# A change to a kernel

A Trainium2 kernel in raw Bass. Each change is traced through the code before it is run; then its result is given, and at the end why.

## The inputs

From the reference program:

~~~python
kernel_name = 'mk_decoder_preln_d1_seqx_r4_4fed4c'
~~~

The reference program's inputs, by name, type and shape:

~~~text
x: float32 [16, 128, 256]
ctx_1024: float32 [16, 128, 256]
L0_attn_mu0: float32 [256]
L0_attn_Wx0: float32 [160, 256]
L0_attn_Wx2: float32 [256, 160]
L0_attn_x_bias: float32 [5, 256]
L0_attn_rW: float32 [128, 256]
L0_attn_wA: float32 [64, 256]
L0_attn_wB: float32 [128, 64]
L0_attn_wb: float32 [128]
L0_attn_kW: float32 [128, 256]
L0_attn_vW: float32 [256, 256]
L0_attn_gA: float32 [64, 256]
L0_attn_gB: float32 [256, 64]
L0_attn_gb: float32 [256]
L0_attn_bonus: float32 [4, 32]
L0_attn_ln_g: float32 [256]
L0_attn_ln_b: float32 [256]
L0_attn_oW: float32 [256, 256]
L0_xattn_Wq: float32 [1024, 256]
L0_xattn_bq: float32 [1024]
L0_xattn_Wk: float32 [1024, 256]
L0_xattn_bk: float32 [1024]
L0_xattn_Wv: float32 [1024, 256]
L0_xattn_bv: float32 [1024]
L0_xattn_Wo: float32 [256, 1024]
L0_xattn_bo: float32 [256]
L0_ffn_router_prob: float32 [4, 512, 4]
L0_ffn_norm_w: float32 [256]
L0_ffn_norm_b: float32 [256]
L0_ffn_q_w: float32 [256, 256]
L0_ffn_q_b: float32 [256]
L0_ffn_k_w: float32 [256, 256]
L0_ffn_k_b: float32 [256]
L0_ffn_v_w: float32 [256, 256]
L0_ffn_v_b: float32 [256]
L0_ffn_o_w: float32 [256, 256]
L0_ffn_o_b: float32 [256]
~~~

## The kernel

This version passes the check below. Parts that the changes do not touch are left out, as marked.

~~~python
from contextlib import ExitStack
import concourse.bass as bass
from concourse import mybir
F32 = mybir.dt.float32
I32 = mybir.dt.int32
ALU = mybir.AluOpType
ACT = mybir.ActivationFunctionType
AX_X = mybir.AxisListType.X
P = 128
B = 16
D = 256
KT = D // P
# ... lines 13 to 15 left out
NMIX, PLR, GLR = 5, 32, 64
# ... lines 17 to 24 stand in the diff
PAIRS = 4
NG = SB * J // PAIRS
NE, NH_C = 4, 8
NTE = P // NE
DH_C = D // NH_C
WIDTH = [D >> e for e in range(NE)]
# ... lines 31 to 33 left out
        self.sem, self.lag, self.per = sem, lag, per
    def now(self, step, k=None):
        return (step - self.lag) * self.per + (self.per if k is None else k)
    def before(self, step):
        return (step - self.lag) * self.per
def decoder_layer(nc, a, out):
    ctx = ExitStack()
    with ctx:
        def sb(name, shape, dt=F32):
            return ctx.enter_context(nc.sbuf_tensor(name, shape, dt))
        def psum(name, shape):
            return ctx.enter_context(nc.psum_tensor(name, shape, F32))
        def sig(name, lag, per=1):
            return Signal(ctx.enter_context(nc.semaphore(name)), lag, per)
        w_x0 = sb("w_x0", [P, KT, NMIX * PLR])
        w_mix = sb("w_mix", [P, NMIX, D])
# ... lines 50 to 57 left out
        x_bias = sb("x_bias", [P, NMIX, KT])
        wb = sb("wb", [P, 1])
        bonus = sb("bonus", [P, 1])
        gb_bc = sb("gb_bc", [P, VD])
# ... lines 62 to 80 left out
        ob_valid = sb("ob_valid", [P, D])
# ... lines 82 to 90 stand in the diff
        a_xn = sb("a_xn", [P, D])
        a_xT = sb("a_xT", [P, KT, P + 1])
        delta = sb("delta", [P, KT, P])
        z0 = sb("z0", [P, KT, P])
        xx = sb("xx", [P, 2, P])
        mix = sb("mix", [P, NMIX, KT, P])
# ... lines 97 to 113 stand in the diff
        ctxT = sb("ctxT", [P, KT, P])
# ... lines 115 to 117 left out
        q_blk = sb("q_blk", [P, SB, J, PAR, H])
        k_st = sb("k_st", [P, SB, J, H])
# ... lines 120 to 141 left out
        pA = psum("pA", [P, 2, 512])
        pC = psum("pC", [P, 2, 512])
# ... lines 144 to 150 stand in the diff
        x_kept = sig("x_kept", A)
# ... lines 152 to 158 stand in the diff
        rk_ready = sig("rk_ready", A); v_ready = sig("v_ready", A)
# ... lines 160 to 170 stand in the diff
        ctx_loaded = sig("ctx_loaded", Bl, 16)
# ... lines 172 to 198 left out
        norm_a, norm_of_b, norm_c, norm_d, norm_o = (Norm(*x) for x in (
            ("norm_a", N, 3), ("norm_of_b", Bl, 3), ("norm_c", C, 3), ("norm_d", C, 4), ("norm_o", A, 4)))
        block = ctx.enter_context(nc.Block())
        def wait_apart(engine, *waits):
            waits = [(sem, value if isinstance(value, int) else engine.to_reg(value)) for sem, value in waits]
            engine.wait_ge(x_loaded.sem, 16)
            for sem, value in waits:
                engine.wait_ge(sem, value)
        def run(engine, body, computes=True):
            in_batch = lambda step: [lag <= step < B + lag for lag in (LAG_N, LAG_A, LAG_B, LAG_C)]
            for step in range(LAG_C + 1):
# ... lines 210 to 216 stand in the diff
                body(step, *in_batch(step))
            with engine.Fori(LAG_C + 1, B) as step:
# ... lines 219 to 238 left out
        weights_bc = [
# ... lines 240 to 250 left out
            (vb_bc[:], a["v_b"].to_broadcast([P, D])),
# ... lines 252 to 263 stand in the diff
                for dst, src in weights_bc:
                    sp.dma_start(dst, src).then_inc(loaded_bc.sem, 16)
            def body(it, in_n, in_a, in_b, in_c):
                if in_b:
                    sp.wait_ge(kb_summed.sem, kb_summed.before(it))
                    sp.dma_start(ctxT[:], a["ctxT"][it - LAG_B].rearrange("(k p) t -> p k t", p=P)).then_inc(ctx_loaded.sem, 16)
                if in_n:
                    sp.wait_ge(a_normed.sem, a_normed.before(it))
# ... lines 272 to 289 left out
        def _(pool):
            for t in zero_fill:
                nc.gpsimd.memset(t if isinstance(t, bass.AP) else t[:], 0.0).then_inc(zeroed.sem, 1)
            pool.wait_ge(zeroed.sem, len(zero_fill))
            count = [0]
            def step_(ins):
                count[0] += 1
                ins.then_inc(made.sem, 1)
# ... lines 298 to 312 stand in the diff
                step_(nc.gpsimd.affine_select(out=m, in_=m, compare_op=ALU.is_ge, fill=0.0, base=0,
                                              pattern=[[-2 * s, n], [0, s]], channel_multiplier=1))
# ... lines 315 to 331 stand in the diff
                for r in range(NEWTON):
                    steps = ((n.t, n.y, n.y, ALU.mult), (n.t, n.t, n.v, ALU.mult),
                             (n.t, three_halves, n.t, ALU.subtract), (n.y, n.y, n.t, ALU.mult))
                    for k, (o, p0, p1, op) in enumerate(steps):
# ... lines 336 to 338 left out
            def body(it, in_n, in_a, in_b, in_c):
# ... lines 340 to 346 left out
                if in_a:
                    pool.wait_ge(edec_ready.sem, edec_ready.before(it))
                    wait_apart(pool, (c_parts.sem, c_parts.now(it)))
                    for l, src, c in ((1, c_ex, 1), (1, c_ex, 3), (0, c_rest, 1), (0, c_ex, 2)):
                        nc.gpsimd.tensor_copy(decay[:, l, c * CHUNK:(c + 1) * CHUNK],
                                              src[:, c * CHUNK:(c + 1) * CHUNK]).then_inc(decay_pool.sem, 1)
                if in_a:
                    last_mix = slice(NMIX - 1, NMIX)
                    pool.wait_ge(mix_ready.sem, mix_ready.now(it))
                    pool.wait_ge(delta_ready.sem, delta_ready.now(it))
                    nc.gpsimd.tensor_tensor(ud[:, last_mix], mix[:, last_mix], delta[:].unsqueeze(1), ALU.mult).then_inc(ud_last.sem, 1)
                    pool.wait_ge(ud_last.sem, ud_last.now(it))
                    pool.wait_ge(v_summed.sem, v_summed.before(it))
# ... lines 360 to 368 stand in the diff
                    pool.wait_ge(k_moved.sem, k_moved.now(it))
                    nc.gpsimd.tensor_tensor(k_st[:], k_st[:], bk[:].unsqueeze(1).unsqueeze(1).to_broadcast([P, SB, J, H]),
                                            ALU.add).then_inc(kb_ready.sem, 1)
                if in_a:
                    nc.gpsimd.tensor_tensor(f_k[:, 2:NL], edec[:, 2:NL], kT[:].unsqueeze(1).to_broadcast([P, NL - 2, P]),
                                            ALU.mult).then_inc(fk_ready.sem, 1)
# ... lines 375 to 397 left out
        def _(pe):
            mm = nc.tensor.matmul
# ... lines 400 to 403 left out
            def project(out_, lhs, rhs, n=KT):
                for k in range(n):
                    last = mm(out_, lhs(k), rhs(k), start=(k == 0), stop=(k == n - 1))
                return last
            def b_project(bank, w, rhs, c0, c1):
# ... lines 409 to 424 stand in the diff
                    s, jh = g // 2, g % 2
                    last = mm(pB[:, 1, g * 64:(g + 1) * 64], q_blk[:, s, jh * PAIRS:(jh + 1) * PAIRS, :, :],
                              k_st[:, s, jh * PAIRS:(jh + 1) * PAIRS, :], start=True, stop=True)
# ... lines 428 to 440 left out
            def body(it, in_n, in_a, in_b, in_c):
# ... lines 442 to 449 left out
                if in_a:
                    pe.wait_ge(z0_ready.sem, z0_ready.now(it))
                    project(pA[:, 1, 0:P], lambda k: w_x0[:, k, 0:P], lambda k: z0[:, k, :])
                    project(pA[0:PLR, 1, P:2 * P], lambda k: w_x0[:, k, P:P + PLR], lambda k: z0[:, k, :])\
                        .then_inc(xx_summed.sem, 1)
                if in_b:
# ... lines 456 to 463 stand in the diff
                    if not isinstance(it, int) or it > LAG_C:
                        pe.wait_ge(ocT_ready.sem, ocT_ready.before(it))
                    turn(pC[:, 1, :], b_xn, b_turned)
# ... lines 467 to 475 stand in the diff
                    b_project(1, w_kb, ctx_of, 4, 8).then_inc(kb_summed.sem, 1)
                if in_a:
                    pe.wait_ge(w1_ready.sem, w1_ready.now(it))
                    mm(pA[:, 1, 3 * P:4 * P], w_wgb[0:GLR, 0:KD], wg[0:GLR, :], start=True, stop=True)\
# ... lines 480 to 510 left out
                if in_a:
                    pe.wait_ge(g1_ready.sem, g1_ready.now(it))
                    pe.wait_ge(v_ready.sem, v_ready.now(it))
# ... lines 514 to 531 stand in the diff
                    pe.wait_ge(vc_ready.sem, vc_ready.now(it))
                    for m in range(KT):
# ... lines 534 to 551 stand in the diff
                    pe.wait_ge(vg_moved.sem, vg_moved.now(it))
                    b_values(0, NG).then_inc(ob_summed.sem, 1)
                if in_c:
                    pe.wait_ge(sc_exp.sem, sc_exp.now(it))
                    for h in range(NH_C):
                        last = nc.tensor.transpose(pC[:, h // 4, (h % 4) * P:(h % 4 + 1) * P], c_e[:, h, :], ident[:])
# ... lines 558 to 584 left out
        def _(act):
            go = nc.scalar.activation
            def valid(dst, src, scale, bias):
                for k in range(KT):
                    e0 = 0
                    while e0 < NE and WIDTH[e0] > k * P:
                        rows = min(P, WIDTH[e0] - k * P)
# ... lines 592 to 598 left out
                        else:
                            last = go(dst[0:rows, k, cols], psl, ACT.Identity, scale=scale[0:rows, k:k + 1],
                                      bias=bias[0:rows, k:k + 1])
                        e0 = e1
                return last
            def k_spread(it):
                act.wait_ge(kb_summed.sem, kb_summed.now(it))
                act.wait_ge(s_summed.sem, s_summed.before(it))
                for hh in range(2):
                    for par in range(PAR):
                        src = pB[hh * DH:(hh + 1) * DH, 1, :].rearrange("p (c r q g) -> p g r q c", c=H // 2, r=PAIRS, q=PAR)
# ... lines 610 to 623 stand in the diff
                    act.wait_ge(a_turned.sem, a_turned.now(it))
# ... lines 625 to 627 left out
                    go(a_xT[:, :, 1:P + 1], pA[:, 0, 0:2 * P].rearrange("p (k t) -> p k t", k=KT), ACT.Copy)\
                        .then_inc(a_xT_ready.sem, 1)
# ... lines 630 to 637 stand in the diff
                    go(b_xT[:], pC[:, 1, 0:2 * P].rearrange("p (k t) -> p k t", k=KT), ACT.Copy)\
                        .then_inc(b_xT_ready.sem, 1)
                    act.wait_ge(vb_summed.sem, vb_summed.now(it))
# ... lines 641 to 647 stand in the diff
                    act.wait_ge(x1_ready.sem, x1_ready.before(it))
                    act.wait_ge(x_loaded.sem, x_loaded.before(it))
                    go(x_keep[:], x_in[:], ACT.Copy).then_inc(x_kept.sem, 1)
                    act.wait_ge(w_summed.sem, w_summed.now(it))
                    act.wait_ge(c_parts.sem, c_parts.before(it))
                    go(nw[:], pA[:, 1, 3 * P:4 * P], ACT.Exp, bias=wb[:, 0:1]).then_inc(w_exp.sem, 1)
                if in_b:
                    k_spread(it)
                if in_c:
                    act.wait_ge(c_turned.sem, c_turned.now(it))
# ... lines 658 to 670 stand in the diff
                    act.wait_ge(fq_ready.sem, fq_ready.before(it))
# ... lines 672 to 678 stand in the diff
                    act.wait_ge(qk_summed.sem, qk_summed.now(it))
                    for m in range(KT):
                        go(q_c[:, m, :], pC[:, 1, m * P:(m + 1) * P], ACT.Identity,
                           bias=qb_c[:, m:m + 1]).then_inc(qc_ready.sem, 1)
                    for m in range(KT):
                        for h in range(4):
                            rows = slice(h * DH_C, (h + 1) * DH_C)
                            last = go(k_blk[rows, m, h, :], pC[rows, 1, 256 + m * P:256 + (m + 1) * P], ACT.Identity,
                                      bias=kb_c[rows, m:m + 1])
                    last.then_inc(kc_ready.sem, 1)
                if in_a:
                    act.wait_ge(g_ready.sem, g_ready.now(it))
                    act.wait_ge(g_times.sem, g_times.before(it))
                    go(g_t[:], g_a[:], ACT.Tanh, scale=0.5).then_inc(g_tanh.sem, 1)
                if in_b:
                    act.wait_ge(s_summed.sem, s_summed.now(it))
                    act.wait_ge(s_shift.sem, s_shift.before(it))
                    for pair in range(PAIRS):
                        rows = slice(pair * 32, (pair + 1) * 32)
                        last = go(s_d[rows, :, :],
# ... lines 699 to 704 stand in the diff
                    go(s_e[:], s_sh[:], ACT.Exp).then_inc(s_exp.sem, 1)
                if in_c:
                    act.wait_ge(sc_nmax.sem, sc_nmax.now(it))
                    act.wait_ge(sc_recip.sem, sc_recip.before(it))
                    for h in range(NH_C):
                        last = go(c_e[:, h, :], pC[:, h // 4, (h % 4) * P:(h % 4 + 1) * P], ACT.Exp,
                                  scale=float(D) ** -0.5, bias=c_nm[:, h:h + 1], accum_out=c_sum[:, h:h + 1])
# ... lines 712 to 729 left out
        def _(dve):
# ... lines 731 to 733 left out
            def statistics(it, norms):
                for n, src in norms:
                    v.bn_stats(n.st[:], src[:]).then_inc(n.stats.sem, 1)
                for n, src in norms:
                    wait_apart(dve, (n.stats.sem, n.stats.now(it)))
                    v.bn_aggr(n.mv[:], n.st[:]).then_inc(n.aggr.sem, 1)
                for n, src in norms:
                    dve.wait_ge(n.aggr.sem, n.aggr.now(it))
                    v.tensor_scalar(n.v[:], n.mv[:, 1:2], EPS, 0.5, ALU.add, ALU.mult).then_inc(n.var_eps.sem, 1)
                for n, src in norms:
                    dve.wait_ge(n.var_eps.sem, n.var_eps.now(it))
                    v.tensor_scalar(n.bits[:], n.v[:].bitcast(I32), 1, None, ALU.logical_shift_right).then_inc(n.halved.sem, 1)
                for n, src in norms:
                    dve.wait_ge(n.halved.sem, n.halved.now(it))
                    v.tensor_scalar(n.y[:].bitcast(I32), n.bits[:], -1.0, RSQRT_BITS, ALU.mult, ALU.add).then_inc(n.guessed.sem, 1)
# ... lines 749 to 762 left out
            def normalise(it, src, dst, n, normed):
                dve.wait_ge(n.newton.sem, n.newton.now(it))
                v.tensor_scalar(dst[:], src[:], n.mv[:, 0:1], n.y[:, 0:1], ALU.subtract, ALU.mult).then_inc(normed.sem, 1)
            def q_spread(it, half):
                dve.wait_ge(qb_summed.sem, qb_summed.now(it, half + 1))
                c0, c1 = half * H // 4, (half + 1) * H // 4
                for hh in range(2):
                    rows = slice(hh * DH, (hh + 1) * DH)
                    for par in range(PAR):
                        src = pB[rows, 0, c0 * P:c1 * P].rearrange("p (c s q j) -> p s q j c", c=H // 4, s=SB, q=PAR)[:, :, par]
                        dst = q_blk[par * DH:(par + 1) * DH, :, :, par, 2 * c0 + hh:2 * c1:2]
                        bias = bq[rows, c0:c1].unsqueeze(1).unsqueeze(1).to_broadcast([DH, SB, J, H // 4])
                        last = v.tensor_tensor(dst, src, bias, ALU.add)
                last.then_inc(qb_ready.sem, 1)
            def shifted_mixes(it, r, i0, n):
                dve.wait_ge(mix_ready.sem, mix_ready.now(it, r + 1))
                d_b = delta[:].unsqueeze(1).to_broadcast([P, n, KT, P])
                v.tensor_tensor(ud[:, i0:i0 + n], mix[:, i0:i0 + n], d_b, ALU.mult).then_inc(ud_ready.sem, 1)
# ... lines 781 to 795 stand in the diff
                    dve.wait_ge(ud_last.sem, ud_last.before(it))
                    v.tensor_tensor(delta[:], a_xT[:, :, 0:P], a_xT[:, :, 1:P + 1], ALU.subtract).then_inc(delta_ready.sem, 1)
                    dve.wait_ge(delta_ready.sem, delta_ready.now(it))
                    dve.wait_ge(xx_summed.sem, xx_summed.before(it))
                    for k in range(KT):
                        v.scalar_tensor_tensor(z0[:, k, :], delta[:, k, :], mu0[:, k:k + 1], a_xT[:, k, 1:P + 1],
                                               ALU.mult, ALU.add).then_inc(z0_ready.sem, 1)
# ... lines 803 to 834 left out
                if in_a:
# ... lines 836 to 844 left out
                    for l in range(2, NL):
# ... lines 846 to 848 left out
                        ref = view(c_in[:])[:, :, 0, s - 1:s].to_broadcast([P, n, s])
                        v.tensor_tensor(view(decay[:, l, :])[:, :, 1, :], view(c_ex[:])[:, :, 1, :], ref, ALU.subtract)
                        v.tensor_tensor(view(decay[:, l, :])[:, :, 0, :], ref, view(c_in[:])[:, :, 0, :], ALU.subtract)\
                            .then_inc(decay_dve.sem, 2 if l > 2 else 1)
                if in_b:
# ... lines 854 to 859 stand in the diff
                        n = P // (2 * s)
# ... lines 861 to 868 stand in the diff
                    dve.wait_ge(edec_ready.sem, edec_ready.now(it))
                    for l in range(2, NL):
                        s = HALVES[l]
                        n = P // (2 * s)
# ... lines 873 to 894 stand in the diff
                    dve.wait_ge(s_max.sem, s_max.now(it))
# ... lines 896 to 902 stand in the diff
                    v.reduce_max(c_mx[:], pC[:].rearrange("p b (h k) -> p (b h) k", k=P), AX_X).then_inc(sc_max.sem, 1)
# ... lines 904 to 910 stand in the diff
# ... lines 911 to 914 left out
                    v.tensor_tensor(s_rm[:], s_r[:].unsqueeze(2).to_broadcast([P, NG, PAR]),
                                    par_mask[:].unsqueeze(1).to_broadcast([P, NG, PAR]), ALU.mult).then_inc(s_scale.sem, 1)
# ... lines 917 to 926 stand in the diff
                    for pair in range(PAIRS):
                        rows = slice(pair * 32, (pair + 1) * 32)
                        last = v.transpose(p_T[rows, :, pair, :, :].rearrange("p g a h -> p g (a h)"),
# ... lines 930 to 944 stand in the diff
# ... lines 945 to 947 left out
# ... lines 948 to 953 stand in the diff
# ... lines 954 to 957 left out
# ... lines 958 to 964 stand in the diff
                    dve.wait_ge(o_scaled.sem, o_scaled.now(it))
                    dve.wait_ge(o_turned.sem, o_turned.before(it))
                    v.tensor_tensor(o_f[:], o_g[:], gate_b[:], ALU.add).then_inc(o_final.sem, 1)
# ... lines 968 to 979 left out
                if in_c:
                    dve.wait_ge(yc_summed.sem, yc_summed.now(it))
                    dve.wait_ge(res_begun.sem, res_begun.now(it))
                    for e in range(NE):
                        rows = slice(e * NTE, (e + 1) * NTE)
# ... lines 985 to 995 left out
    row = lambda t: con(t.reshape(1, -1))
# ... lines 997 to 1022 left out
~~~

## The check

Each version is built for the chip and then run in the instruction-level simulator with its race detector on. The run must end, and the outputs must be finite and agree with the reference within bounds. A version can fail by a data race, a semaphore race, a deadlock, NaN or inf, wrong values, a read of memory that it has not written, or a refusal by the build. The simulator fills memory that was never written with NaN and refuses most reads of bytes that still belong to an earlier tile.

## Change 1, to the kernel above

~~~diff
--- before.py
+++ after.py
@@ -17,8 +17,9 @@
 KD, VD, NH_A = 128, 256, 4
 DK_A, DV_A = KD // NH_A, VD // NH_A
 CHUNK = 32
-HALVES = [64, 32, 16, 8, 4, 2, 1]
+HALVES = [64, 32, 16, 8, 4, 2]
 NL = len(HALVES)
+NCOPY = 2
 H, DH = 16, 64
 HD = H * DH
 SB, PAR, J = 8, 2, 8
@@ -82,9 +83,11 @@
         ident = sb("ident", [P, P])
         zeros = sb("zeros", [P, P])
         three_halves = sb("three_halves", [P, 1])
-        level_mask = sb("level_mask", [P, NL, NH_A, P // 2], I32)
-        head_ones = sb("head_ones", [P, NH_A])
+        level_mask = sb("level_mask", [P, NL - NCOPY, NH_A, P // 2], I32)
+        near_mask = sb("near_mask", [P, NH_A, P], I32)
+        ub_q = sb("ub_q", [P, P]); ub_k = sb("ub_k", [P, P])
         par_mask = sb("par_mask", [P, PAR])
+        slot_mask = sb("slot_mask", [P, 2])
         chunk_keep = sb("chunk_keep", [P, P])
         x_in = sb("x_in", [P, D])
         x_keep = sb("x_keep", [P, D])
@@ -97,17 +100,16 @@
         ud = sb("ud", [P, NMIX, KT, P])
         xv = sb("xv", [P, NMIX, KT, P])
         wg = sb("wg", [P, P])
-        qT = sb("qT", [P, P]); kT = sb("kT", [P, P])
+        kT = sb("kT", [P, P])
         v_a = sb("v_a", [P, VD])
         g_a = sb("g_a", [P, VD]); g_t = sb("g_t", [P, VD]); g_gt = sb("g_gt", [P, VD])
         gate = sb("gate", [P, VD]); gate_g = sb("gate_g", [P, VD]); gate_b = sb("gate_b", [P, VD])
         nw = sb("nw", [P, P]); c_in = sb("c_in", [P, P]); c_ex = sb("c_ex", [P, P]); c_rest = sb("c_rest", [P, P])
         decay = sb("decay", [P, NL, P]); edec = sb("edec", [P, NL, P])
-        q_blkA = sb("q_blkA", [P, NH_A, P])
-        f_q = sb("f_q", [P, NL, NH_A, P // 2]); f_k = sb("f_k", [P, NL, P])
-        quk = sb("quk", [P, P]); dterm = sb("dterm", [P, NH_A])
+        q_blkA = sb("q_blkA", [P, 2, P])
+        f_q = sb("f_q", [P, NL, 2, P // 2]); f_k = sb("f_k", [P, NL, P])
+        n_q = sb("n_q", [P, 2, P]); n_k = sb("n_k", [P, P])
         attT = sb("attT", [P, NH_A, P])
-        dv = sb("dv", [P, VD]); o_a = sb("o_a", [P, VD])
         o_n = sb("o_n", [P, VD]); o_g = sb("o_g", [P, VD]); o_f = sb("o_f", [P, VD])
         o_T = sb("o_T", [P, KT, P])
         x1 = sb("x1", [P, D])
@@ -144,7 +146,7 @@
         pB = psum("pB", [P, 2, 1024])
         loaded_a = sig("loaded_a", 0); loaded_bc = sig("loaded_bc", 0); ln_halved = sig("ln_halved", 0)
         zeroed = sig("zeroed", 0); zeroed_bc = sig("zeroed_bc", 0); made = sig("made", 0)
-        MADE = 7 + NL * (3 + NH_A) + PAR * (3 + PAIRS)
+        MADE = 6 + (NL - NCOPY) * (3 + NH_A) + 3 + NH_A + PAR * (3 + PAIRS) + 2 * (3 + 2)
         N, A, Bl, C = LAG_N, LAG_A, LAG_B, LAG_C
         x_loaded = sig("x_loaded", N, 16)
         a_normed = sig("a_normed", N)
@@ -152,7 +154,7 @@
         a_turned = sig("a_turned", A); a_xT_ready = sig("a_xT_ready", A)
         delta_ready = sig("delta_ready", A); z0_ready = sig("z0_ready", A, 2)
         xx_summed = sig("xx_summed", A); xx_ready = sig("xx_ready", A, 2)
-        mix_summed = sig("mix_summed", A, 3); mix_ready = sig("mix_ready", A, 3)
+        mix_summed = sig("mix_summed", A, 2); mix_ready = sig("mix_ready", A, 3)
         ud_ready = sig("ud_ready", A, 2); xv_ready = sig("xv_ready", A, 2); ud_last = sig("ud_last", A); xv_last = sig("xv_last", A)
         rk_summed = sig("rk_summed", A); v_summed = sig("v_summed", A); w1_summed = sig("w1_summed", A); w1_ready = sig("w1_ready", A); g1_ready = sig("g1_ready", A)
         w_summed = sig("w_summed", A); g_summed = sig("g_summed", A)
@@ -160,11 +162,10 @@
         w_exp = sig("w_exp", A); g_ready = sig("g_ready", A); g_tanh = sig("g_tanh", A); g_times = sig("g_times", A)
         gate_ready = sig("gate_ready", A); gates_ready = sig("gates_ready", A, 2)
         c_in_ready = sig("c_in_ready", A); c_parts = sig("c_parts", A, 2)
-        decay_dve = sig("decay_dve", A, 12); decay_pool = sig("decay_pool", A, 4)
-        edec_ready = sig("edec_ready", A); fq_ready = sig("fq_ready", A, NL); fk_ready = sig("fk_ready", A, 2)
-        quk_ready = sig("quk_ready", A); att_summed = sig("att_summed", A, 4); att_kept = sig("att_kept", A, NL)
-        dterm_ready = sig("dterm_ready", A); dv_ready = sig("dv_ready", A)
-        oa_summed = sig("oa_summed", A); oa_ready = sig("oa_ready", A)
+        decay_dve = sig("decay_dve", A, 10); decay_pool = sig("decay_pool", A, 4)
+        edec_ready = sig("edec_ready", A); fq_ready = sig("fq_ready", A, 1 + NL); fk_ready = sig("fk_ready", A, 3)
+        att_summed = sig("att_summed", A, 2); att_copied = sig("att_copied", A); att_kept = sig("att_kept", A, 1 + NL - NCOPY)
+        oa_summed = sig("oa_summed", A)
         o_normed = sig("o_normed", A)
         o_scaled = sig("o_scaled", A); o_final = sig("o_final", A); o_turned = sig("o_turned", A); oT_ready = sig("oT_ready", A)
         ya_summed = sig("ya_summed", A); x1_ready = sig("x1_ready", A)
@@ -210,7 +211,7 @@
                 if step == LAG_A and computes:
                     engine.wait_ge(loaded_a.sem, 16 * len(weights_a))
                     engine.wait_ge(made.sem, MADE)
-                    engine.wait_ge(ln_halved.sem, 2)
+                    engine.wait_ge(ln_halved.sem, 4)
                 if step == LAG_B and computes:
                     engine.wait_ge(loaded_bc.sem, 16 * len(weights_bc))
                     engine.wait_ge(zeroed_bc.sem, len(zero_fill_bc))
@@ -252,12 +253,11 @@
         ]
         weights_bc += [(ob_valid[e * NTE:(e + 1) * NTE, 0:WIDTH[e]], a["o_b"][:, 0:WIDTH[e]].to_broadcast([NTE, WIDTH[e]]))
                        for e in range(NE)]
-        zero_fill = [w_mix[:, 0:NMIX - 1, :], ident, a_xT, zeros, head_ones, par_mask, attT, q_blkA]
+        zero_fill = [ident, a_xT, zeros, par_mask, slot_mask, attT]
         zero_fill_bc = [ob_valid, q_blk, p_T, c_xT, k_blk, c_oT]
         @block.sync
         def _(sp):
             def load_weights():
-                sp.wait_ge(zeroed.sem, 1)
                 for dst, src in weights_a:
                     sp.dma_start(dst, src).then_inc(loaded_a.sem, 16)
                 sp.wait_ge(zeroed_bc.sem, len(zero_fill_bc))
@@ -298,15 +298,13 @@
                 pool.wait_ge(made.sem, count[0])
             step_(nc.gpsimd.affine_select(out=ident[:], in_=ident[:], compare_op=ALU.not_equal, fill=1.0, base=0,
                                           pattern=[[-1, P]], channel_multiplier=1))
-            step_(nc.gpsimd.memset(head_ones[:], 1.0))
-            step_(nc.gpsimd.affine_select(out=head_ones[:], in_=head_ones[:], compare_op=ALU.is_ge, fill=0.0, base=0,
-                                          pattern=[[-DK_A, NH_A]], channel_multiplier=1))
-            step_(nc.gpsimd.affine_select(out=head_ones[:], in_=head_ones[:], compare_op=ALU.is_ge, fill=0.0,
-                                          base=DK_A - 1, pattern=[[DK_A, NH_A]], channel_multiplier=-1))
+            step_(nc.gpsimd.memset(ub_q[:], 1.0))
+            step_(nc.gpsimd.memset(ub_k[:], 1.0))
             step_(nc.gpsimd.memset(three_halves[:], 1.5))
             step_(nc.gpsimd.memset(chunk_keep[:], 1.0))
             step_(nc.gpsimd.memset(chunk_keep[:].rearrange("p (c t) -> p c t", t=CHUNK)[:, :, 0:1], 0.0))
-            for l, s in enumerate(HALVES):
+            for l in range(NCOPY, NL):
+                s = HALVES[l]
                 m = zeros[:, 0:P // 2].rearrange("p (b r) -> p b r", r=s)
                 n = P // (2 * s)
                 step_(nc.gpsimd.memset(zeros[:, 0:P // 2], 1.0))
@@ -315,17 +313,25 @@
                 step_(nc.gpsimd.affine_select(out=m, in_=m, compare_op=ALU.is_ge, fill=0.0, base=s - 1,
                                               pattern=[[2 * s, n], [0, s]], channel_multiplier=-1))
                 for h in range(NH_A):
-                    step_(nc.gpsimd.tensor_copy(level_mask[:, l, h, :], zeros[:, 0:P // 2]))
-            for par in range(PAR):
-                m = zeros[:, 0:PAIRS]
+                    step_(nc.gpsimd.tensor_copy(level_mask[:, l - NCOPY, h, :], zeros[:, 0:P // 2]))
+            pairs_of = zeros[:].rearrange("p (b r) -> p b r", r=2)
+            step_(nc.gpsimd.memset(zeros[:], 1.0))
+            step_(nc.gpsimd.affine_select(out=pairs_of, in_=pairs_of, compare_op=ALU.is_ge, fill=0.0, base=0,
+                                          pattern=[[-2, P // 2], [0, 2]], channel_multiplier=1))
+            step_(nc.gpsimd.affine_select(out=zeros[:], in_=zeros[:], compare_op=ALU.is_ge, fill=0.0, base=0,
+                                          pattern=[[1, P]], channel_multiplier=-1))
+            for h in range(NH_A):
+                step_(nc.gpsimd.tensor_copy(near_mask[:, h, :], zeros[:]))
+            for mask, u, width in ((par_mask, 0, H), (par_mask, 1, H), (slot_mask, 0, DK_A), (slot_mask, 1, DK_A)):
+                n = P // (2 * width)
+                m = zeros[:, 0:n]
                 step_(nc.gpsimd.memset(m, 1.0))
-                step_(nc.gpsimd.affine_select(out=m, in_=m, compare_op=ALU.is_ge, fill=0.0, base=-par * H,
-                                              pattern=[[-PAR * H, PAIRS]], channel_multiplier=1))
-                step_(nc.gpsimd.affine_select(out=m, in_=m, compare_op=ALU.is_ge, fill=0.0, base=par * H + H - 1,
-                                              pattern=[[PAR * H, PAIRS]], channel_multiplier=-1))
-                for pair in range(PAIRS):
-                    step_(nc.gpsimd.tensor_tensor(par_mask[:, par:par + 1], par_mask[:, par:par + 1],
-                                                  m[:, pair:pair + 1], ALU.add))
+                step_(nc.gpsimd.affine_select(out=m, in_=m, compare_op=ALU.is_ge, fill=0.0, base=-u * width,
+                                              pattern=[[-2 * width, n]], channel_multiplier=1))
+                step_(nc.gpsimd.affine_select(out=m, in_=m, compare_op=ALU.is_ge, fill=0.0, base=u * width + width - 1,
+                                              pattern=[[2 * width, n]], channel_multiplier=-1))
+                for b in range(n):
+                    step_(nc.gpsimd.tensor_tensor(mask[:, u:u + 1], mask[:, u:u + 1], m[:, b:b + 1], ALU.add))
             assert count[0] == MADE
             def rstd_of(it, n):
                 pool.wait_ge(n.guessed.sem, n.guessed.now(it))
@@ -360,9 +366,10 @@
                     nc.gpsimd.tensor_tensor(xv[:, last_mix], ud[:, last_mix], a_xT[:, :, 1:P + 1].unsqueeze(1), ALU.add)\
                         .then_inc(xv_last.sem, 1)
                 if in_a:
-                    pool.wait_ge(edec_ready.sem, edec_ready.now(it))
                     pool.wait_ge(rk_ready.sem, rk_ready.now(it))
                     pool.wait_ge(att_summed.sem, att_summed.before(it))
+                    nc.gpsimd.tensor_tensor(n_k[:], kT[:], ub_k[:], ALU.mult).then_inc(fk_ready.sem, 1)
+                    pool.wait_ge(edec_ready.sem, edec_ready.now(it))
                     nc.gpsimd.tensor_tensor(f_k[:, 0:2], edec[:, 0:2], kT[:].unsqueeze(1).to_broadcast([P, 2, P]),
                                             ALU.mult).then_inc(fk_ready.sem, 1)
                 if in_b:
@@ -409,16 +416,24 @@
                 for c in range(c0, c1):
                     last = project(pB[:, bank, c * P:(c + 1) * P], lambda k: w[:, k, c * P:(c + 1) * P], rhs)
                 return last
-            def mixes(r, bank, which):
-                for n, i in enumerate(which):
-                    for k in range(KT):
-                        rows, t = (slice(0, P), 0) if i < NMIX - 1 else (slice(0, PLR), 1)
-                        last = mm(pA[:, bank, (n * KT + k) * P:(n * KT + k + 1) * P], w_mix[rows, i, k * P:(k + 1) * P],
-                                  xx[rows, t, :], start=True, stop=True)
+            def mixes(which):
+                for k in range(KT):
+                    for i in which:
+                        r = i % (NMIX - 1)
+                        t, c = i // (NMIX - 1), (r // 2 * KT + k) * P
+                        rows = slice(r * PLR, (r + 1) * PLR)
+                        last = mm(pA[:, r % 2, c:c + P], w_mix[rows, i, k * P:(k + 1) * P], xx[rows, t, :], start=True, stop=True)
                 last.then_inc(mix_summed.sem, 1)
-            def levels(bank, which):
+            def near():
+                for u in range(2):
+                    rows = slice(u * 64, (u + 1) * 64)
+                    last = mm(pA[:, u, 0:256], n_k[rows, :], n_q[rows, :, :], start=True, stop=True)
+                return last
+            def levels(at, which):
                 for n, l in enumerate(which):
-                    last = mm(pA[:, bank, n * 256:(n + 1) * 256], f_k[:, l, :], f_q[:, l, :, :], start=True, stop=True)
+                    for u in range(2):
+                        rows = slice(u * 64, (u + 1) * 64)
+                        last = mm(pA[:, u, at + n * P:at + (n + 1) * P], f_k[rows, l, :], f_q[rows, l, :, :], start=True, stop=True)
                 return last
             def b_scores(g0, g1):
                 for g in range(g0, g1):
@@ -456,8 +471,7 @@
                     mm(pB[:, 0, 512:1024], ctx_of(0), w_vb[:, 0, 512:1024], start=True, stop=False)
                 if in_a:
                     pe.wait_ge(xx_ready.sem, xx_ready.now(it))
-                    mixes(0, 0, (0, 1))
-                    mixes(1, 1, (2, 3))
+                    mixes((0, 1, 2, 3))
                 if in_b:
                     mm(pB[:, 0, 512:1024], ctx_of(1), w_vb[:, 1, 512:1024], start=False, stop=True).then_inc(vb_summed.sem, 1)
                     pe.wait_ge(b_normed.sem, b_normed.now(it))
@@ -467,9 +481,8 @@
                     pe.wait_ge(x2_ready.sem, x2_ready.before(it))
                     b_project(1, w_kb, ctx_of, 0, 4)
                 if in_a:
-                    pe.wait_ge(mix_ready.sem, mix_ready.now(it, 1))
-                    mixes(2, 0, (4,))
                     pe.wait_ge(mix_ready.sem, mix_ready.now(it, 2))
+                    mixes((4,))
                     pe.wait_ge(xv_ready.sem, xv_ready.now(it, 1))
                     project(pA[0:GLR, 1, 2 * P:3 * P], lambda k: w_wa[:, k, :], lambda k: xv[:, 1, k, :]).then_inc(w1_summed.sem, 1)
                 if in_b:
@@ -514,18 +527,15 @@
                     mm(pA[:, 1, VD:2 * VD], wg[GLR:P, :], w_wgb[GLR:P, :], start=True, stop=True)\
                         .then_inc(g_summed.sem, 1)
                     pe.wait_ge(rk_ready.sem, rk_ready.now(it))
-                    pe.wait_ge(fk_ready.sem, fk_ready.now(it, 1))
-                    pe.wait_ge(fq_ready.sem, fq_ready.now(it, 2))
-                    levels(0, (0, 1)).then_inc(att_summed.sem, 1)
+                    pe.wait_ge(g_ready.sem, g_ready.now(it))
+                    pe.wait_ge(fk_ready.sem, fk_ready.now(it, 2))
+                    pe.wait_ge(fq_ready.sem, fq_ready.now(it, 1 + NCOPY))
+                    near()
+                    levels(256, (0, 1)).then_inc(att_summed.sem, 1)
                 if in_b:
                     pe.wait_ge(kb_ready.sem, kb_ready.now(it))
                     pe.wait_ge(qb_ready.sem, qb_ready.now(it))
                     b_scores(0, NG).then_inc(s_summed.sem, 1)
-                if in_a:
-                    pe.wait_ge(g_ready.sem, g_ready.now(it))
-                    pe.wait_ge(fk_ready.sem, fk_ready.now(it))
-                    pe.wait_ge(fq_ready.sem, fq_ready.now(it, 4))
-                    levels(1, (2, 3)).then_inc(att_summed.sem, 1)
                 if in_c:
                     pe.wait_ge(qc_ready.sem, qc_ready.now(it))
                     pe.wait_ge(kc_ready.sem, kc_ready.now(it))
@@ -534,18 +544,17 @@
                         last = mm(pC[:, m, :], q_c[:, m, :], k_blk[:, m, :, :], start=True, stop=True)
                     last.then_inc(sc_summed.sem, 1)
                 if in_a:
+                    pe.wait_ge(fk_ready.sem, fk_ready.now(it))
                     pe.wait_ge(fq_ready.sem, fq_ready.now(it))
-                    pe.wait_ge(att_kept.sem, att_kept.now(it, 2))
-                    levels(0, (4, 5)).then_inc(att_summed.sem, 1)
-                    pe.wait_ge(att_kept.sem, att_kept.now(it, 4))
-                    pe.wait_ge(quk_ready.sem, quk_ready.now(it))
-                    levels(1, (6,))
-                    mm(pA[:, 1, 256:256 + NH_A], quk[:], head_ones[:], start=True, stop=True).then_inc(att_summed.sem, 1)
+                    pe.wait_ge(att_kept.sem, att_kept.now(it, 1))
+                    levels(0, (2, 3, 4, 5)).then_inc(att_summed.sem, 1)
                 if in_a:
                     pe.wait_ge(att_kept.sem, att_kept.now(it))
                     for h in range(NH_A):
-                        last = mm(pA[:, 0, h * DV_A:(h + 1) * DV_A], attT[:, h, :], v_a[:, h * DV_A:(h + 1) * DV_A],
-                                  start=True, stop=True)
+                        for half in range(2):
+                            rows = slice(half * 64, (half + 1) * 64)
+                            last = mm(pA[rows, 0, h * DV_A:(h + 1) * DV_A], attT[:, h, rows], v_a[:, h * DV_A:(h + 1) * DV_A],
+                                      start=True, stop=True)
                     last.then_inc(oa_summed.sem, 1)
                 if in_b:
                     pe.wait_ge(p_turned.sem, p_turned.now(it))
@@ -610,14 +619,14 @@
                         dst = k_st[par * DH:(par + 1) * DH].rearrange("p s (j r) h -> p (s j) r h", r=PAIRS)
                         last = go(dst[:, :, :, hh::2], src[:, :, :, par], ACT.Copy)
                 last.then_inc(k_moved.sem, 1)
-            def mix_out(it, r, bank, which):
-                act.wait_ge(mix_summed.sem, mix_summed.now(it, r + 1))
+            def mix_out(it, r, which):
+                act.wait_ge(mix_summed.sem, mix_summed.now(it, r))
                 act.wait_ge(ud_ready.sem, ud_ready.before(it))
                 act.wait_ge(ud_last.sem, ud_last.before(it))
-                for n, i in enumerate(which):
+                for i in which:
                     for k in range(KT):
-                        last = go(mix[:, i, k, :], pA[:, bank, (n * KT + k) * P:(n * KT + k + 1) * P], ACT.Identity,
-                                  bias=x_bias[:, i, k:k + 1])
+                        c = (i % (NMIX - 1) // 2 * KT + k) * P
+                        last = go(mix[:, i, k, :], pA[:, i % (NMIX - 1) % 2, c:c + P], ACT.Identity, bias=x_bias[:, i, k:k + 1])
                 last.then_inc(mix_ready.sem, 1)
             def body(it, in_n, in_a, in_b, in_c):
                 if in_a:
@@ -630,8 +639,8 @@
                     act.wait_ge(xx_summed.sem, xx_summed.now(it))
                     go(xx[:, 0, :], pA[:, 1, 0:P], ACT.Tanh).then_inc(xx_ready.sem, 1)
                     go(xx[0:PLR, 1, :], pA[0:PLR, 1, P:2 * P], ACT.Tanh).then_inc(xx_ready.sem, 1)
-                    mix_out(it, 0, 0, (0, 1))
-                    mix_out(it, 1, 1, (2, 3))
+                    mix_out(it, 1, (0, 1))
+                    mix_out(it, 1, (2, 3))
                 if in_b:
                     act.wait_ge(b_turned.sem, b_turned.now(it))
                     act.wait_ge(qb_summed.sem, qb_summed.before(it))
@@ -641,7 +650,7 @@
                     act.wait_ge(vb_ready.sem, vb_ready.before(it))
                     go(v_raw[:], pB[:, 0, :], ACT.Copy).then_inc(v_out.sem, 1)
                 if in_a:
-                    mix_out(it, 2, 0, (4,))
+                    mix_out(it, 2, (4,))
                     act.wait_ge(w1_summed.sem, w1_summed.now(it))
                     act.wait_ge(g_summed.sem, g_summed.before(it))
                     go(wg[0:GLR, :], pA[0:GLR, 1, 2 * P:3 * P], ACT.Tanh).then_inc(w1_ready.sem, 1)
@@ -658,13 +667,10 @@
                     valid(c_xT, pC[:, 0, :], norm_w, norm_b).then_inc(c_xT_ready.sem, 1)
                 if in_a:
                     act.wait_ge(rk_summed.sem, rk_summed.now(it))
-                    act.wait_ge(quk_ready.sem, quk_ready.before(it))
                     act.wait_ge(fq_ready.sem, fq_ready.before(it))
                     act.wait_ge(fk_ready.sem, fk_ready.before(it))
-                    go(qT[:], pA[:, 0, 0:P], ACT.Copy)
-                    for h in range(NH_A):
-                        rows = slice(h * DK_A, (h + 1) * DK_A)
-                        go(q_blkA[rows, h, :], pA[rows, 0, 0:P], ACT.Copy)
+                    for slot in range(2):
+                        go(q_blkA[:, slot, :], pA[:, 0, 0:P], ACT.Identity, scale=slot_mask[:, slot:slot + 1])
                     go(kT[:], pA[:, 0, P:2 * P], ACT.Copy).then_inc(rk_ready.sem, 1)
                     act.wait_ge(decay_dve.sem, decay_dve.now(it))
                     act.wait_ge(decay_pool.sem, decay_pool.now(it))
@@ -672,7 +678,6 @@
                     go(edec[:], decay[:], ACT.Exp, scale=-1.0).then_inc(edec_ready.sem, 1)
                     act.wait_ge(v_summed.sem, v_summed.now(it))
                     act.wait_ge(oa_summed.sem, oa_summed.before(it))
-                    act.wait_ge(dv_ready.sem, dv_ready.before(it))
                     go(v_a[:], pA[:, 1, 0:VD], ACT.Copy).then_inc(v_ready.sem, 1)
                     go(wg[GLR:P, :], pA[GLR:P, 1, 2 * P:3 * P], ACT.Tanh).then_inc(g1_ready.sem, 1)
                 if in_c:
@@ -699,6 +704,16 @@
                                   pB[rows, 1, :].rearrange("p (g q h) -> p g q h", q=PAIRS, h=H)[:, :, pair, :],
                                   ACT.Copy, scale=float(DH) ** -0.5)
                     last.then_inc(s_dense.sem, 1)
+                if in_a:
+                    act.wait_ge(att_summed.sem, att_summed.now(it, 1))
+                    act.wait_ge(oa_summed.sem, oa_summed.before(it))
+                    for l, rows in ((0, slice(0, 64)), (1, slice(0, 32)), (1, slice(64, 96))):
+                        s = HALVES[l]
+                        n = rows.start // (2 * s)
+                        src = pA[rows, :, 256 + l * P:256 + (l + 1) * P].rearrange("p u (a t) -> p u a t", a=2)[:, :, :, n * s:(n + 1) * s]
+                        dst = attT[rows, :, (2 * n + 1) * s:(2 * n + 2) * s].rearrange("p (u a) t -> p u a t", u=2)
+                        last = go(dst, src, ACT.Copy)
+                    last.then_inc(att_copied.sem, 1)
                 if in_b:
                     act.wait_ge(s_shift.sem, s_shift.now(it))
                     act.wait_ge(p_masked.sem, p_masked.before(it))
@@ -781,15 +796,20 @@
                 x_b = a_xT[:, :, 1:P + 1].unsqueeze(1).to_broadcast([P, n, KT, P])
                 dve.wait_ge(ud_ready.sem, ud_ready.now(it, r + 1))
                 v.tensor_tensor(xv[:, i0:i0 + n], ud[:, i0:i0 + n], x_b, ALU.add).then_inc(xv_ready.sem, 1)
+            def keep_near(it):
+                dve.wait_ge(att_copied.sem, att_copied.now(it))
+                v.copy_predicated(attT[:].rearrange("p (u a) t -> p u a t", u=2), near_mask[:].rearrange("p (u a) t -> p u a t", u=2),
+                                  pA[:, :, 0:256].rearrange("p u (a t) -> p u a t", a=2)).then_inc(att_kept.sem, 1)
             def keep(it, which):
                 for l in which:
                     s = HALVES[l]
-                    if l:
-                        wait_apart(dve, (att_kept.sem, att_kept.now(it, l)))
-                    heads = lambda t: t.rearrange("p h (n s) -> p h n s", s=s)
-                    upper = attT[:].rearrange("p h (n u s) -> p h n u s", u=2, s=s)[:, :, :, 1, :]
-                    src = pA[:, (l // 2) % 2, (l % 2) * 256:(l % 2 + 1) * 256].rearrange("p (h n s) -> p h n s", h=NH_A, s=s)
-                    v.copy_predicated(upper, heads(level_mask[:, l, :, :]), src).then_inc(att_kept.sem, 1)
+                    wait_apart(dve, (att_kept.sem, att_kept.now(it, l - NCOPY + 1)))
+                    for u in range(2):
+                        heads = lambda t: t.rearrange("p h (n s) -> p h n s", s=s)
+                        upper = attT[:, 2 * u:2 * u + 2].rearrange("p h (n u s) -> p h n u s", u=2, s=s)[:, :, :, 1, :]
+                        src = pA[:, u, (l - NCOPY) * P:(l - NCOPY + 1) * P].rearrange("p (h n s) -> p h n s", h=2, s=s)
+                        last = v.copy_predicated(upper, heads(level_mask[:, l - NCOPY, 2 * u:2 * u + 2, :]), src)
+                    last.then_inc(att_kept.sem, 1)
             def body(it, in_n, in_a, in_b, in_c):
                 if in_a:
                     dve.wait_ge(a_xT_ready.sem, a_xT_ready.now(it))
@@ -854,6 +874,9 @@
                     dve.wait_ge(s_summed.sem, s_summed.before(it))
                     q_spread(it, 0)
                 if in_a:
+                    dve.wait_ge(rk_ready.sem, rk_ready.now(it))
+                    dve.wait_ge(att_summed.sem, att_summed.before(it))
+                    v.tensor_tensor(n_q[:], q_blkA[:], ub_q[:].unsqueeze(1).to_broadcast([P, 2, P]), ALU.mult).then_inc(fq_ready.sem, 1)
                     dve.wait_ge(edec_ready.sem, edec_ready.now(it))
                     for l in range(0, 2):
                         s = HALVES[l]
@@ -861,8 +884,12 @@
                         upper = lambda t: t.rearrange("p h (n u s) -> p h n u s", u=2, s=s)[:, :, :, 1, :]
                         e_b = edec[:, l, :].rearrange("p (n u s) -> p n u s", u=2, s=s)[:, :, 1, :]
                         v.tensor_tensor(f_q[:, l, :, :].rearrange("p h (n s) -> p h n s", s=s),
-                                        e_b.unsqueeze(1).to_broadcast([P, NH_A, n, s]), upper(q_blkA[:]), ALU.mult)\
+                                        e_b.unsqueeze(1).to_broadcast([P, 2, n, s]), upper(q_blkA[:]), ALU.mult)\
                             .then_inc(fq_ready.sem, 1)
+                if in_a:
+                    dve.wait_ge(g_summed.sem, g_summed.now(it))
+                    dve.wait_ge(gate_ready.sem, gate_ready.before(it))
+                    v.tensor_tensor(g_a[:], pA[:, 1, VD:2 * VD], gb_bc[:], ALU.add).then_inc(g_ready.sem, 1)
                 if in_b:
                     q_spread(it, 1)
                 if in_a:
@@ -873,22 +900,15 @@
                         upper = lambda t: t.rearrange("p h (n u s) -> p h n u s", u=2, s=s)[:, :, :, 1, :]
                         e_b = edec[:, l, :].rearrange("p (n u s) -> p n u s", u=2, s=s)[:, :, 1, :]
                         v.tensor_tensor(f_q[:, l, :, :].rearrange("p h (n s) -> p h n s", s=s),
-                                        e_b.unsqueeze(1).to_broadcast([P, NH_A, n, s]), upper(q_blkA[:]), ALU.mult)\
+                                        e_b.unsqueeze(1).to_broadcast([P, 2, n, s]), upper(q_blkA[:]), ALU.mult)\
                             .then_inc(fq_ready.sem, 1)
-                if in_a:
-                    dve.wait_ge(g_summed.sem, g_summed.now(it))
-                    dve.wait_ge(gate_ready.sem, gate_ready.before(it))
-                    v.tensor_tensor(g_a[:], pA[:, 1, VD:2 * VD], gb_bc[:], ALU.add).then_inc(g_ready.sem, 1)
                 if in_c:
                     dve.wait_ge(vc_summed.sem, vc_summed.now(it))
                     dve.wait_ge(oc_summed.sem, oc_summed.before(it))
                     v.tensor_tensor(v_c[:], pC[:, 0, 256:512], vb_bc[:], ALU.add).then_inc(vc_ready.sem, 1)
                 if in_a:
-                    dve.wait_ge(rk_ready.sem, rk_ready.now(it))
-                    dve.wait_ge(att_summed.sem, att_summed.before(it))
-                    v.scalar_tensor_tensor(quk[:], qT[:], bonus[:, 0:1], kT[:], ALU.mult, ALU.mult).then_inc(quk_ready.sem, 1)
                     wait_apart(dve, (att_summed.sem, att_summed.now(it, 1)), (oa_summed.sem, oa_summed.before(it)))
-                    keep(it, (0, 1))
+                    keep_near(it)
                 if in_b:
                     dve.wait_ge(s_dense.sem, s_dense.now(it))
                     v.reduce_max(s_mx[:], s_d[:], AX_X).then_inc(s_max.sem, 1)
@@ -896,7 +916,7 @@
                     v.tensor_tensor(s_sh[:], s_d[:], s_mx[:].unsqueeze(2).to_broadcast([P, NG, H]), ALU.subtract)\
                         .then_inc(s_shift.sem, 1)
                 if in_a:
-                    wait_apart(dve, (att_summed.sem, att_summed.now(it, 2)))
+                    wait_apart(dve, (att_summed.sem, att_summed.now(it)))
                     keep(it, (2, 3))
                 if in_c:
                     dve.wait_ge(sc_summed.sem, sc_summed.now(it))
@@ -904,7 +924,6 @@
                     dve.wait_ge(sc_max.sem, sc_max.now(it))
                     v.tensor_scalar(c_nm[:], c_mx[:], -float(D) ** -0.5, None, ALU.mult).then_inc(sc_nmax.sem, 1)
                 if in_a:
-                    wait_apart(dve, (att_summed.sem, att_summed.now(it, 3)))
                     keep(it, (4, 5))
                 if in_b:
                     dve.wait_ge(s_exp.sem, s_exp.now(it))
@@ -917,10 +936,6 @@
                     dve.wait_ge(s_scale.sem, s_scale.now(it))
                     v.tensor_tensor(p_m[:], s_e[:].unsqueeze(2).to_broadcast([P, NG, PAR, H]),
                                     s_rm[:].unsqueeze(3).to_broadcast([P, NG, PAR, H]), ALU.mult).then_inc(p_masked.sem, 1)
-                if in_a:
-                    wait_apart(dve, (att_summed.sem, att_summed.now(it, 4)))
-                    keep(it, (6,))
-                    v.tensor_copy(dterm[:], pA[:, 1, 256:256 + NH_A]).then_inc(dterm_ready.sem, 1)
                 if in_b:
                     dve.wait_ge(p_masked.sem, p_masked.now(it))
                     dve.wait_ge(ob_summed.sem, ob_summed.before(it))
@@ -930,15 +945,8 @@
                                            p_m[rows].rearrange("p g a h -> p g (a h)"))
                     last.then_inc(p_turned.sem, 1)
                 if in_a:
-                    dve.wait_ge(dterm_ready.sem, dterm_ready.now(it))
-                    dve.wait_ge(v_ready.sem, v_ready.now(it))
-                    v.tensor_tensor(dv[:].rearrange("p (h d) -> p h d", h=NH_A), v_a[:].rearrange("p (h d) -> p h d", h=NH_A),
-                                    dterm[:].unsqueeze(2).to_broadcast([P, NH_A, DV_A]), ALU.mult).then_inc(dv_ready.sem, 1)
                     dve.wait_ge(oa_summed.sem, oa_summed.now(it))
-                    dve.wait_ge(dv_ready.sem, dv_ready.now(it))
-                    v.tensor_tensor(o_a[:], pA[:, 0, 0:VD], dv[:], ALU.add).then_inc(oa_ready.sem, 1)
-                    dve.wait_ge(oa_ready.sem, oa_ready.now(it))
-                    statistics(it, [(norm_o, o_a)])
+                    statistics(it, [(norm_o, pA[:, 0, 0:VD])])
                 if in_n:
                     dve.wait_ge(x_loaded.sem, x_loaded.now(it))
                     statistics(it, [(norm_a, x_in)])
@@ -948,6 +956,9 @@
                     normalise(it, x_in, a_xn, norm_a, a_normed)
                 if isinstance(it, int) and it == LAG_N:
                     dve.wait_ge(loaded_a.sem, 16 * len(weights_a))
+                    dve.wait_ge(made.sem, 3)
+                    for t, odd in ((ub_q, 0), (ub_k, 1)):
+                        v.tensor_copy(t[:, odd::2], bonus[:, 0:1].to_broadcast([P, P // 2])).then_inc(ln_halved.sem, 1)
                     for t in (lng_half, lnb_half):
                         v.tensor_scalar(t[:], t[:], 0.5, None, ALU.mult).then_inc(ln_halved.sem, 1)
                 if in_c:
@@ -958,7 +969,7 @@
                     v.tensor_tensor(c_o[:], pC[:, 0, 0:D].rearrange("p (h d) -> p h d", d=DH_C),
                                     c_r[:].unsqueeze(2).to_broadcast([P, NH_C, DH_C]), ALU.mult).then_inc(oc_ready.sem, 1)
                 if in_a:
-                    normalise(it, o_a, o_n, norm_o, o_normed)
+                    normalise(it, pA[:, 0, 0:VD], o_n, norm_o, o_normed)
                     dve.wait_ge(o_normed.sem, o_normed.now(it))
                     dve.wait_ge(gates_ready.sem, gates_ready.now(it))
                     v.tensor_tensor(o_g[:], o_n[:], gate_g[:], ALU.mult).then_inc(o_scaled.sem, 1)
~~~

### Trace

1. Hunks in order.
- `HALVES` loses 1, so NL = 6; `NCOPY = 2`.
- SBUF: `level_mask` [P,4,4,64]; new `near_mask`, `ub_q`, `ub_k`, `slot_mask`, `n_q`, `n_k`; `q_blkA` and `f_q` go to 2 slots; `qT`, `quk`, `dterm`, `dv`, `o_a` are removed.
- `MADE` recomputed. Per-trip counts: `mix_summed` 2, `decay_dve` 10, `fq_ready` 7, `fk_ready` 3, `att_summed` 2, `att_kept` 5, new `att_copied`. `ln_halved` wait 4.
- `zero_fill` drops `w_mix` and `q_blkA`; SP drops its `zeroed` wait.
- Pool builds the new masks and computes `n_k`.
- PE: `mixes` on 32-row slices; `near` and `levels` on 64-row slices, bank u of `pA`; the output matmul in two partition halves.
- ACT: new `mix_out` indices, `q_blkA` through `slot_mask`, copies of levels 0 and 1 into `attT`.
- DVE: `keep_near`, `keep`, `n_q`, `g_a` moved earlier, norm read from `pA[:, 0, 0:VD]`, `ub_q`/`ub_k` filled.

2. `MADE`. The formula gives 6 + 4·7 + 7 + 2·7 + 2·5 = 65. Steps: six singles; four levels of 3 + 4; near 3 + 4; `par_mask` n = 128/32 = 4, twice 7; `slot_mask` n = 2, twice 5. The sum is 65, so the assert holds. `made >= 3` covers both `ub` memsets before DVE overwrites alternate columns. Four increments meet `ln_halved` 4.

3. Per-trip counts. `decay_dve`: the printed loop gave 1 + 2·4 = 9 of 12, leaving 3 in unprinted lines; now 1 + 2·3 + 3 = 10. `fq_ready`: `n_q`, l = 0..1, l = 2..5, total 7. `fk_ready`: `n_k`, `f_k[:, 0:2]`, `f_k[:, 2:NL]`, total 3. `att_kept`: near gives 1; l = 2..5 wait for 1, 2, 3, 4 and end at 5. With j = it − LAG_A, PE waits for 1 and 5 at j = 0, 41 and 45 at j = 8, 76 and 80 at j = 15. All agree with their producers.

4. Dropped zero fill. `mixes` reads `w_mix[r*32:(r+1)*32, i]` only. The old contraction over 128 rows of `xx[:, 0]` with zero padding points to block i at rows 32i, but the `weights_a` destinations are left out. `q_blkA[:, slot, :]` is written in full each trip before `rk_ready`. Nothing left in `zero_fill` is visibly a DMA target of `weights_a`.

5. `mixes((0, 1, 2, 3))` by hand. `pA` is [P, 2, 512] fp32, so each middle index is one 2 KiB bank.
- k = 0: i=0 rows 0-31, bank 0, cols 0-127; i=1 rows 32-63, bank 1, cols 0-127; i=2 rows 64-95, bank 0, cols 256-383; i=3 rows 96-127, bank 1, cols 256-383.
- k = 1: the same rows and banks, cols 128-255 and 384-511.
`mix_out` computes the same `c` and bank, so the indices match. A row start of 96 is among the tile positions listed by the Trainium skill, "TensorE: Matmul & The Clock Gate", which also states that matmuls on distinct 32-row groups run concurrently, a few ns apart.
Do two row tiles write one bank together? i=0 (row tile 0) and i=2 (row tile 64) both write bank 0 on all 128 partitions; i=1 and i=3 both write bank 1. The eight matmuls have no wait between them, only `last.then_inc(mix_summed.sem, 1)`. The Trainium skill, "PSUM — Partial Sum Buffer", states that different row tiles cannot access one bank at the same time, that software must synchronise them, and that such writes raise the collision error at four or more columns. These have 128 columns; disjoint columns do not help. Alternating `r % 2` separates only adjacent instructions, while four tiles can be in flight. The old code used all 128 rows here and had no such pair. This is a bank conflict on the first `in_a` trip.

6. `mixes((4,))`: r = 0, t = 1, rows 0-31, bank 0, cols 0-255, one row tile. `mix_ready.now(it, 2)` puts it after ACT's reads of both banks.

7. `near` and `levels`. u=0 uses rows 0-63 into bank 0, u=1 rows 64-127 into bank 1: one row tile per bank. Near takes cols 0-255, levels 0 and 1 cols 256-511. Earlier readers: bank 0 closed by `rk_ready`, bank 1 by `v_ready`, `g1_ready` and the moved `pe.wait_ge(g_ready...)`. ACT reads after `att_summed.now(it, 1)`, DVE after `att_copied`, and PE overwrites cols 0-511 after `att_kept.now(it, 1)`. The three engines take the banks in turn.

8. SBUF hazards. `n_q`, `n_k` and `f_q` are rewritten after `att_summed.before(it)`. `kT` and `q_blkA` are rewritten after `fq_ready.before` and `fk_ready.before`. ACT writes `attT` after `oa_summed.before`, which follows the last `att_kept`. The two `u` passes of `keep` write different heads. The removed waits (`quk_ready`, `dv_ready`, `dterm_ready`, `oa_ready`) guarded removed buffers, or `kT` and `v_a` against reads by the removed `quk` and `dv` instructions; `v_a` keeps `oa_summed.before`.

9. Values. `slot_mask[:, 0]` is 1 on partitions 0-31 and 64-95, so the head is 2u + a, as the rearranges assume. `near_mask` keeps p ≥ 2·⌊t/2⌋ and p ≤ t. The even diagonal takes `bonus` from `ub_q`, the odd diagonal from `ub_k`, and the pair (even p, odd t) takes 1·1. That equals the old s = 1 level if `c_ex[t]` = `c_in[t−1]`; those lines are left out. Level 0 copies rows 0-63 into cols 64-127. Level 1 copies rows 0-31 into cols 32-63 and rows 64-95 (n = 1, source 32-63) into cols 96-127. These are the blocks the old mask selected.

10. Moved `g_a`. It waits for `g_summed`, issued after `g1_ready` and `v_ready`, so ACT has left bank 1. Whether PE needs the second `q_spread` before `g_summed` is decided in lines 480-510, left out.

11. Norm from PSUM. `bn_stats` and `tensor_scalar` each take one PSUM tensor input on VectorE, which is legal, after `oa_summed.now(it)`. Bank 0 stays live until `o_normed`. The next PE writer of bank 0 is in lines 558-584, left out. SBUF use shrinks overall.

12. Weighing. Counts, masks and cross-engine order close on the printed lines. The one fault shown is step 5: row tiles 0 and 64 share bank 0, and 32 and 96 share bank 1, with nothing but queue order between them. It occurs on every schedule at trip LAG_A, ahead of the open points in steps 10 and 11. The forecast is a PSUM bank conflict in `mixes`.

Verdict before the run: it fails with a data race (chance of passing: 36 in 100).

### Result

The version failed with a data race.

~~~text
PsumBankConflict: PSUM bank conflict (core 0): PE WRITE(pA) and the earlier PE WRITE(pA) both use PSUM bank 0, partitions 0-31, and nothing orders them: the earlier instruction is PE instruction #7 and engine PE is only synchronized with PE instructions through #6. PSUM collision: two Tensor Engine matmuls from different row tiles (stationary operands at SBUF partitions 0 and 64, tiling mode 32x128) write the same PSUM bank quadrant (partitions 0-127 and 0-127) without ordering. The PE array runs different row tiles of one tiling mode concurrently; on trn2 this is NRT error 1004 (PSUM_COLLISION) at 4 or more fp32 columns per matmul and silently wrong sums at 1-2 columns.
Prior Instruction I-928 :  PE Matmult wait:S[xx_ready]>=2 out=[dt.float32@pA_set:[[1024, 128], [1, 128]]] in=[dt.float32@xx_set:[[256, 32], [1, 128]], dt.float32@w_mix_set:[[1280, 32], [1, 128]]] start_tensor_calc=True stop_tensor_calc=True tile_size=(32, 128) tile_position=(0, 0) 
Current Instruction I-930 :  PE Matmult out=[dt.float32@pA_set+256:[[1024, 128], [1, 128]]] in=[dt.float32@xx_set+16384:[[256, 32], [1, 128]], dt.float32@w_mix_set+82432:[[1280, 32], [1, 128]]] start_tensor_calc=True stop_tensor_calc=True tile_size=(32, 128) tile_position=(64, 0) 
  F
~~~

## Trying a fix

Step 5 found it: I-928 is `i=0` at row tile 0, I-930 is `i=2` at row tile 64 (`pA_set+256`), both in bank 0. Bank 1 has the same pair, `i=1` and `i=3`. Each bank needs a completion wait between its row tiles, with ACT kept out.

~~~diff
--- before.py
+++ after.py
@@ -155,5 +155,5 @@
         delta_ready = sig("delta_ready", A); z0_ready = sig("z0_ready", A, 2)
         xx_summed = sig("xx_summed", A); xx_ready = sig("xx_ready", A, 2)
-        mix_summed = sig("mix_summed", A, 2); mix_ready = sig("mix_ready", A, 3)
+        mix_summed = sig("mix_summed", A, 3); mix_ready = sig("mix_ready", A, 3)
         ud_ready = sig("ud_ready", A, 2); xv_ready = sig("xv_ready", A, 2); ud_last = sig("ud_last", A); xv_last = sig("xv_last", A)
         rk_summed = sig("rk_summed", A); v_summed = sig("v_summed", A); w1_summed = sig("w1_summed", A); w1_ready = sig("w1_ready", A); g1_ready = sig("g1_ready", A)
@@ -472,5 +472,7 @@
                 if in_a:
                     pe.wait_ge(xx_ready.sem, xx_ready.now(it))
-                    mixes((0, 1, 2, 3))
+                    mixes((0, 1))
+                    pe.wait_ge(mix_summed.sem, mix_summed.now(it, 1))
+                    mixes((2, 3))
                 if in_b:
                     mm(pB[:, 0, 512:1024], ctx_of(1), w_vb[:, 1, 512:1024], start=False, stop=True).then_inc(vb_summed.sem, 1)
@@ -640,6 +642,6 @@
                     go(xx[:, 0, :], pA[:, 1, 0:P], ACT.Tanh).then_inc(xx_ready.sem, 1)
                     go(xx[0:PLR, 1, :], pA[0:PLR, 1, P:2 * P], ACT.Tanh).then_inc(xx_ready.sem, 1)
-                    mix_out(it, 1, (0, 1))
-                    mix_out(it, 1, (2, 3))
+                    mix_out(it, 2, (0, 1))
+                    mix_out(it, 2, (2, 3))
                 if in_b:
                     act.wait_ge(b_turned.sem, b_turned.now(it))
@@ -651,5 +653,5 @@
                     go(v_raw[:], pB[:, 0, :], ACT.Copy).then_inc(v_out.sem, 1)
                 if in_a:
-                    mix_out(it, 2, (4,))
+                    mix_out(it, 3, (4,))
                     act.wait_ge(w1_summed.sem, w1_summed.now(it))
                     act.wait_ge(g_summed.sem, g_summed.before(it))
~~~

The wait on `mix_summed` covers all four matmuls of `mixes((0, 1))`, since PE completes them in order. ACT reads only after the second count, so neither bank has a reader during `mixes((2, 3))`. Three calls give three increments, matching the new `per`. PE waits on its own earlier work, so no cycle arises. The remaining risk is a fault hidden so far, likely around the moved `g_a` or the norm from PSUM, where lines are left out. Chance of passing: 77 in 100.

The patched version passed the check.

The run confirms that the patched version passes in the simulator; it was not run on a chip. The patch cures the fault: one wait orders the row tiles in both banks. It gives up the overlap of blocks 0 and 1 with blocks 2 and 3 on PE.

## Why change 1 failed

The deciding rule is in the Trainium skill, "PSUM — Partial Sum Buffer": different row tiles must not access one bank at once, and software must synchronise them; queue order is not enough. Before the change, `slice(0, P)` put these matmuls on all 128 rows, so no two row tiles met in a bank. A chip would be harmed too: at 128 fp32 columns per matmul that page reports error 1004.

The trace in hindsight. Step 5 decided it, and its bank 1 pair (row tiles 32 and 96) is the same fault, which the failing run did not reach; the patched version orders it by the same wait. Steps 4, 9, 10 and 11 and the `decay_dve` count in step 3 rested on left-out lines. The patched version keeps that code, 32-row reads of `w_mix` without zero fill included, so those doubts close in the simulator, not for the chip. Step 12 said too much when it closed the counts and the cross-engine order on the printed lines: the `decay_dve` count and the order in steps 10 and 11 need lines that are left out.

To carry over. When a change turns full-height matmuls into matmuls on 32- or 64-partition operand slices, list the row tile and PSUM bank of every matmul. Where two row tiles of one tiling mode write one bank × quadrant, check that a wait or an explicit drain holds the later write until the earlier one has completed; a wait on something else does not order them. Alternating banks between neighbouring instructions or using disjoint columns does not separate them.
